# A change to a kernel

A Trainium2 kernel in raw Bass. Each change is traced through the code before it is run; then its result is given, and at the end why.

## The inputs

The reference program's inputs, by name, type and shape:

~~~text
x: float32 [2, 1024, 256]
cond_2048: float32 [2, 512]
cond_1024: float32 [2, 256]
mask_BxS_ik0: int32 [2, 1024]
mask_BxS_ff1: float32 [2, 1024]
L0_cond_ln_g: float32 [256]
L0_cond_ln_b: float32 [256]
L0_cond_ada_w: float32 [768, 512]
L0_cond_ada_b: float32 [768]
L0_cond_in_proj_w: float32 [1024, 256]
L0_cond_conv_w: float32 [512, 4]
L0_cond_conv_b: float32 [512]
L0_cond_x_proj_w: float32 [96, 512]
L0_cond_dt_proj_w: float32 [512, 64]
L0_cond_dt_proj_b: float32 [512]
L0_cond_A_log: float32 [512, 16]
L0_cond_D_param: float32 [512]
L0_cond_out_proj_w: float32 [256, 512]
L1_cond_norm1_g: float32 [256]
L1_cond_norm1_b: float32 [256]
L1_cond_norm2_g: float32 [256]
L1_cond_norm2_b: float32 [256]
L1_cond_Wx: float32 [512, 256]
L1_cond_bx: float32 [512]
L1_cond_Wz: float32 [512, 256]
L1_cond_bz: float32 [512]
L1_cond_Wf: float32 [256, 512]
L1_cond_bf: float32 [256]
L1_cond_Wada: float32 [768, 512]
L1_cond_bada: float32 [768]
L1_cond_Wc1: float32 [512, 512]
L1_cond_bc1: float32 [512]
L1_cond_Wc2: float32 [512, 512]
L1_cond_bc2: float32 [512]
L1_cond_Wdbc1: float32 [96, 512]
L1_cond_Wdt1: float32 [512, 64]
L1_cond_bdt1: float32 [512]
L1_cond_Alog1: float32 [512, 16]
L1_cond_Dp1: float32 [512]
L1_cond_Wdbc2: float32 [96, 512]
L1_cond_Wdt2: float32 [512, 64]
L1_cond_bdt2: float32 [512]
L1_cond_Alog2: float32 [512, 16]
L1_cond_Dp2: float32 [512]
L2_cond_norm_scale: float32 [256]
L2_cond_norm_bias: float32 [256]
L2_cond_Wq: float32 [256, 256]
L2_cond_bq: float32 [256]
L2_cond_Wk: float32 [256, 256]
L2_cond_bk: float32 [256]
L2_cond_Wv: float32 [256, 256]
L2_cond_bv: float32 [256]
L2_cond_film_emb_W: float32 [512, 512]
L2_cond_film_emb_b: float32 [512]
L2_cond_film_norm_scale: float32 [256]
L2_cond_film_norm_bias: float32 [256]
L2_cond_film_out_W: float32 [256, 256]
L2_cond_film_out_b: float32 [256]
L3_cond_norm_w: float32 [256]
L3_cond_norm_b: float32 [256]
L3_cond_q_w: float32 [256, 256]
L3_cond_q_b: float32 [256]
L3_cond_k_w: float32 [256, 256]
L3_cond_k_b: float32 [256]
L3_cond_v_w: float32 [256, 256]
L3_cond_v_b: float32 [256]
L3_cond_emb_w: float32 [512, 512]
L3_cond_emb_b: float32 [512]
L3_cond_sb_norm_w: float32 [256]
L3_cond_sb_norm_b: float32 [256]
L3_cond_out_w: float32 [256, 256]
L3_cond_out_b: float32 [256]
~~~

## The kernel

This version passes the check below. Parts that the changes do not touch are left out, as marked.

~~~python
import concourse.bass as bass
import concourse.mybir as mybir
from concourse.alu_op_type import AluOpType as ALU
from contextlib import ExitStack
F32 = mybir.dt.float32
BF16 = mybir.dt.bfloat16
I32 = mybir.dt.int32
ACT = mybir.ActivationFunctionType
AX = mybir.AxisListType
P = 128
BATCH = 2
SEQ = 1024
D = 256
# ... lines 14 to 17 left out
HEADS = 16
HD = D // HEADS
# ... lines 20 to 22 left out
TT = SEQ // P
TC = 512
CHUNKS = SEQ // TC
# ... lines 26 to 46 left out
WA_Q, WA_K, WA_V, WA_O, NWA = 0, KD * D, 2 * KD * D, 3 * KD * D, 4 * KD * D
TERMS = [(0, 0), (0, 1), (1, 0), (1, 1), (0, 2), (2, 0)]
K_MAX = len(TERMS) * HD + 3
K_EXP = K_MAX + 3
MASKED = -1000000.0
# ... lines 52 to 58 stand in the diff
NEVER = -1e30
STAGES = [("ada", 0, len(ADA_PIECES[0]))]
for _b in range(BATCH):
    STAGES += [("0xT", _b, 4), ("0in", _b, 16), ("0xp", _b, 2), ("0dt", _b, 8)]
    if _b == 0:
# ... lines 64 to 89 left out
def build(nc, x, cond_t, cols_in, rows_in, ada_w, ada_b, w0, w1, wdt, w23, mask2_row, mask2_col, mask3_row, mask3_col,
          out):
    ctx = ExitStack()
    with ctx:
        def sb(name, shape, dt=F32):
            return ctx.enter_context(nc.sbuf_tensor(name, shape, dt))
        def sem(name):
            return ctx.enter_context(nc.semaphore(name))
        xt = sb("xt", [P, BATCH * TT, D])
        xn_next = sb("xn_next", [P, TT, D])
        slots = sb("slots", [P, 5, KE * SEQ])
        wl1 = sb("wl1", [P, max(NW1, 4 * TT * D)])
        wdts = sb("wdts", [RANK, 3, DI])
        wl23 = sb("wl23", [P, 2, NWA])
# ... lines 104 to 109 left out
        bcs = sb("bcs", [3 * 2 * NS, SEQ], BF16)
        ident = sb("ident", [P, P])
# ... lines 112 to 128 left out
        psum = ctx.enter_context(nc.psum_tensor("psum", [P, 8, 512], F32))
        scr_ada = nc.dram_tensor("scr_ada", [BATCH, NADA], F32)
        scr_qk = nc.dram_tensor("scr_qk", [BATCH, 2, 3, D, SEQ], BF16)
        scr_mask = nc.dram_tensor("scr_mask", [BATCH, 3, SEQ], BF16)
        scr_max = nc.dram_tensor("scr_max", [JOBS, 3, UNITS, P], BF16)
        A, B, C, E, F = range(5)
# ... lines 135 to 152 left out
        xp_out = hflat[0:XP, 0:SEQ]
        xp_late = ada[:, :, :].rearrange("p b n -> p (b n)")[0:XP, 0:SEQ]
        dt_low, bc_raw, bc_rest = xp_out[0:RANK, :], xp_out[RANK:XP, :], hflat[RANK:XP, SEQ:2 * SEQ]
        bc_hi = hflat[RANK:XP, 2 * SEQ:2 * SEQ + SEQ // 2].bitcast(BF16)
        bc_mid = hflat[RANK:XP, 2 * SEQ + SEQ // 2:3 * SEQ].bitcast(BF16)
        SCANS = [("0", 0, 0, C, False), ("0", 1, 0, C, False)]
        for b in range(BATCH):
            SCANS += [("1", b, 1, C, False), ("1", b, 2, F, True)]
# ... lines 161 to 188 left out
        ld_stack = [sem(f"ld_stack{n}") for n in range(QUADS)]
        ld_max = [sem(f"ld_max{n}") for n in range(QUADS)]
        scored, maxed = sem("scored"), sem("maxed")
        max_found, max_turned, max_read = sem("max_found"), sem("max_turned"), sem("max_read")
        max_split, max_stored = sem("max_split"), sem("max_stored")
        v3_ready, quads_clear, v_quad_ready = sem("v3_ready"), sem("quads_clear"), sem("v_quad_ready")
        shifted, exped, weighed_v = sem("shifted"), sem("exped"), sem("weighed_v")
        o_out, o_turned, inverted, normalized = sem("o_out"), sem("o_turned"), sem("inverted"), sem("normalized")
        class Layer2:
            def __init__(self, areas, scalars, head_scalars):
# ... lines 199 to 205 left out
                self.never = areas[5][:, KD * P:KD * P + SEQ]
# ... lines 207 to 211 left out
        L2 = [Layer2([slots[:, n, h * half_slot:(h + 1) * half_slot] for n, h in halves], small[:, 0:3 * KD], gain[:, :]),
# ... lines 213 to 215 left out
        def part(flat, dims, **kw):
            return flat.rearrange(dims, **kw)
        x3 = [part(wl1[:, 0:2048], "p (i d) -> p i d", i=TT), xn_next[:, :, :]]
        x3T = [part(a, "p (k t) -> p k t", k=KD) for a in (wl1[:, 2048:4096], slots[:, E, 0:2048])]
        q3T = [part(a, "p (k t) -> p k t", k=KD) for a in (wl1[:, 4096:6144], slots[:, E, 2048:4096])]
        k3T = part(wl1[:, 6144:8192], "p (k t) -> p k t", k=KD)
        v3 = [part(hflat[:, b * 2048:(b + 1) * 2048], "p (i d) -> p i d", i=TT) for b in range(BATCH)]
        rest3 = wl1[:, 0:2048]
        q_parts = [slots[:, F, n * 1024:n * 1024 + 1024].bitcast(BF16) for n in range(3)]
        k_parts = [slots[:, F, 3072:4096].bitcast(BF16), wl1[:, 2048:3072].bitcast(BF16), wl1[:, 3072:4096].bitcast(BF16)]
        stacks = [slots[:, n, :].bitcast(BF16).rearrange("p (s h t) -> p s h t", s=2, h=QH) for n in range(QUADS)]
        y3 = [part(wl1[:, b * 2048:(b + 1) * 2048], "p (i d) -> p i d", i=TT) for b in range(BATCH)]
        h3T = [part(wl1[:, a:a + 2048], "p (k t) -> p k t", k=KD) for a in (4096, 6144)]
# ... lines 229 to 235 stand in the diff
        max_parts = [shift[0:UNITS, P:P + 64].bitcast(BF16), shift[0:UNITS, P + 64:2 * P].bitcast(BF16),
                     heads[0:UNITS, 0:64].bitcast(BF16)]
        inv3 = head_scale[:, :].rearrange("p (i h) -> p i h", i=TT)
        def sync_layer2(sp):
            for b in range(BATCH):
                sp.dma_start(L2[b].mask, mask2_row[b:b + 1, :].to_broadcast([P, SEQ])).then_inc(ld_mask2, 16)
        def sync_mask3(sp):
            for b in range(BATCH):
                if b:
                    sp.wait_ge(mask_split, b)
                sp.dma_start(bc_raw, mask3_row[b:b + 1, :].to_broadcast([XP - RANK, SEQ])).then_inc(ld_mask3, 16)
# ... lines 247 to 250 left out
        def sync_layer3(sp):
# ... lines 252 to 258 left out
            def load_stack(job):
                b, quad = job // QUADS, job % QUADS
                for r, pair in enumerate(TERMS):
                    for side in range(2):
                        src = scr_qk[b, side, pair[side]].rearrange("(g h d) t -> g d h t", g=QUADS, d=HD)[quad]
                        sp.dma_start(stacks[quad][r * HD:(r + 1) * HD, side], src).then_inc(ld_stack[quad], 16)
                mask_src = scr_mask[b].rearrange("r (o t) -> r o t", o=1).to_broadcast([3, QH, SEQ])
                sp.dma_start(stacks[quad][K_MAX - 3:K_MAX, 1], mask_src).then_inc(ld_stack[quad], 16)
            def load_max(job):
# ... lines 268 to 271 left out
                quad = job % QUADS
                sp.dma_start(stacks[quad][K_MAX:K_EXP, 0], scr_max[job].rearrange("r (h i) n -> r h (i n)", i=TT)).then_inc(ld_max[quad], 16)
            store_parts(0)
            sp.wait_ge(ones_set, 1)
            for job in range(QUADS - 1):
                load_stack(job)
            store_parts(1)
            sp.wait_ge(ones_set, 2)
            load_stack(QUADS - 1)
            load_max(0)
            for job in range(JOBS):
# ... lines 283 to 289 stand in the diff
            def state(n, k):
                pool.wait_ge(c_out, cc * NS + n + 1)
                for p in range(PAIRS):
                    if c < CHUNKS - 1:
# ... lines 294 to 297 left out
                    pool.tensor_tensor(h, h, cbuf[:, k:k + 1, :].to_broadcast([P, 2, TC]), ALU.mult).then_inc(weighed, 1)
            with pool.Fori(0, NS // 2) as i:
                for k in range(2):
                    state(i * 2 + k, k)
        def pool_norms(pool, b):
            pool.wait_ge(x1_normalized, b + 1)
            pool.tensor_tensor(x1, x1, per_column(gain[:, :]), ALU.mult).then_inc(pool_step, 1)
# ... lines 305 to 307 left out
            pool.tensor_tensor(xn_next[:, :, :], xn_next[:, :, :], per_column(rows[:, R_G2:R_G2 + D]), ALU.mult).then_inc(pool_step, 1)
            pool.wait_ge(pool_step, 2 * b + 2)
            pool.tensor_tensor(xn_next[:, :, :], xn_next[:, :, :], per_column(rows[:, R_B2:R_B2 + D]), ALU.add).then_inc(xn_ready, 1)
        def pool_attention(pool):
            pool.wait_ge(x_updated, 3 * BATCH)
            pool.memset(slots[96:K_EXP, A:E, :], TWO_ONES).then_inc(ones_set, 1)
            pool.wait_ge(ones_set, 1)
            pool.wait_ge(qk_split, 2 * BATCH)
            pool.memset(slots[96:K_EXP, E:E + 1, :], TWO_ONES).then_inc(ones_set, 1)
            pool.wait_ge(ones_set, 2)
            for n in range(2):
                ins = pool.memset(v_quad[n], 0.0)
            ins.then_inc(quads_clear, 1)
            pool.wait_ge(quads_clear, 1)
            for n in range(2):
                ins = pool.memset(v_quad[n][:, :, :, HD:HD + 1], 1.0)
            ins.then_inc(quads_clear, 1)
            for job in range(JOBS):
                b, quad = job // QUADS, job % QUADS
                pool.wait_ge(v3_ready, b + 1)
# ... lines 328 to 334 stand in the diff
            w2, w3 = (wl23[:, n, :].rearrange("p (w k m) -> p w k m", w=4, k=KD) for n in range(2))
            for b in range(BATCH):
                if b:
                    pe.wait_ge(xn_ready, 2 * BATCH + b + 1)
# ... lines 339 to 343 left out
            for b in range(BATCH):
                pe.wait_ge(kn_ready, b + 1)
                g = FIRST["2k", b]
                for pair in range(TT // 2):
                    ps = bank(g)
                    for q in range(2):
                        t0 = (pair * 2 + q) * P
                        for k in range(KD):
                            last = pe.transpose(ps[:, q * D + k * P:q * D + (k + 1) * P], L2[b].kT[:, k, t0:t0 + P], ident[:, :])
                    last.then_inc(prod, 1)
                    g += 1
            for b in range(BATCH):
# ... lines 356 to 358 left out
                for k in range(KD):
                    for i in range(TT):
                        last = pe.matmul(ps[:, k * P:(k + 1) * P], L2[b].v[:, i, k * P:(k + 1) * P],
                                         L2[b].k[:, i, k * P:(k + 1) * P], start=i == 0, stop=i == TT - 1)
                last.then_inc(prod, 1)
# ... lines 364 to 366 left out
            for b in range(BATCH):
# ... lines 368 to 370 left out
                for pair in range(TT // 2):
                    ps = bank(g)
                    for q in range(2):
                        t0 = (pair * 2 + q) * P
                        for k in range(KD):
                            last = pe.matmul(ps[:, q * D + k * P:q * D + (k + 1) * P], L2[b].qT[:, k, t0:t0 + P],
                                             L2[b].outer[:, k, :], start=True, stop=True)
                    last.then_inc(prod, 1)
# ... lines 379 to 385 stand in the diff
                pe.wait_ge(evac, FIRST["3qT", b])
                project(FIRST["3qT", b], w3[:, 0], x3T[b], KD, KD)
# ... lines 388 to 475 stand in the diff
                pe.wait_ge(h_ready, n * BATCH + b + 1)
                to_wide(FIRST[layer + "hT", b], h[b])
                pe.wait_ge(evac, FIRST[layer + "hT", b] + 4)
                to_tokens(FIRST[layer + "out", b], hT[b], w, KD)
        def scalar_attention(act, move, wide_out, tokens_out, project_out, deviation, load_table):
# ... lines 481 to 487 left out
            load_table(ACT.Exp)
            for b in range(BATCH):
                act.wait_ge(q_shifted, b + 1)
                act.activation(L2[b].q_flat, L2[b].q_flat, ACT.Exp).then_inc(q_exp, 1)
                act.wait_ge(k_masked, b + 1)
                for k in range(KD):
                    ins = act.activation(L2[b].kT[:, k, :], L2[b].kT[:, k, :], ACT.Exp, bias=L2[b].k_neg_max[:, k:k + 1],
                                         accum_out=L2[b].k_den[:, k:k + 1])
                ins.then_inc(k_exp, 1)
            for b in range(BATCH):
                tokens_out(FIRST["2k", b], L2[b].k)
            for b in range(BATCH):
                g = FIRST["2m", b]
                move(g, L2[b].outer, psum[:, g % 8, 0:KD * P].rearrange("p (k e) -> p k e", k=KD))
            for b in range(BATCH):
                wide_out(FIRST["2qT", b], L2[b].qT)
# ... lines 504 to 510 stand in the diff
                    for half in range(2):
                        at = half * 512
                        act.wait_ge(prod, g + 1)
                        act.activation(hi[:, mt, at:at + 512], psum[:, g % 8, :], ACT.Identity, bias=cols[:, bias + mt:bias + mt + 1])
                        move(g, dst[:, mt, at:at + 512], bias=cols[:, bias + mt:bias + mt + 1])
# ... lines 516 to 518 left out
            for b in range(BATCH):
                wide_out(FIRST["3xT", b], x3T[b])
                if b:
                    act.wait_ge(parts_stored, 96 * b)
                split_out(FIRST["3qT", b], q3T[b], q_parts[0], C_BQ3)
                tokens_out(FIRST["3v", b], v3[b])
                if b:
                    act.wait_ge(qk_split, 2 * b)
# ... lines 527 to 539 stand in the diff
            for b in range(BATCH):
                load_table(ACT.Silu)
                act.wait_ge(h_conditioned, n * BATCH + b + 1)
                act.activation(h[b], h[b], ACT.Silu).then_inc(h_ready, 1)
                wide_out(FIRST[layer + "hT", b], hT[b])
# ... lines 545 to 547 left out
        def vector_attention(dve, link, normalize, condition, affine, shift_queries):
# ... lines 549 to 560 left out
            dve.sem_inc(rows_used, 1)
# ... lines 562 to 568 left out
            for b in range(BATCH):
                dve.tensor_scalar(L2[b].never, L2[b].mask, 1.0, NEVER, ALU.is_equal, ALU.mult)
            for b in range(BATCH):
# ... lines 572 to 576 left out
                dve.tensor_tensor(m.v, m.v, per_token(keep2[:, b * TT:(b + 1) * TT]), ALU.mult).then_inc(v_ready, 1)
                dve.wait_ge(evac, FIRST["2kT", b] + 4)
                link(dve.tensor_tensor(m.kT, m.kT, m.never.rearrange("p (o t) -> p o t", o=1).to_broadcast([P, KD, SEQ]), ALU.add))
                dve.tensor_reduce(m.k_neg_max, m.kT, AX.X, ALU.max, negate=True).then_inc(k_masked, 1)
            for b in range(BATCH):
                m = L2[b]
                dve.wait_ge(k_exp, b + 1)
                link(dve.reciprocal(m.k_inv, m.k_den))
                for k in range(KD):
                    ins = dve.tensor_scalar(m.kT[:, k, :], m.kT[:, k, :], m.k_inv[:, k:k + 1], None, ALU.mult)
                ins.then_inc(kn_ready, 1)
                dve.wait_ge(q_exp, b + 1)
                link(dve.tensor_reduce(m.head_inv, by_head(m.q), AX.X, ALU.add))
                link(dve.reciprocal(m.head_inv, m.head_inv))
                dve.tensor_tensor(by_head(m.q), by_head(m.q), over_head(m.head_inv), ALU.mult).then_inc(qn_ready, 1)
            for b in range(BATCH):
                dve.wait_ge(evac, FIRST["2m", b] + 1)
                dve.tensor_tensor(L2[b].outer, L2[b].outer, heads[:, :].rearrange("p (o e) -> p o e", o=1).to_broadcast([P, KD, P]),
                                  ALU.mult).then_inc(outer_ready, 1)
# ... lines 596 to 603 stand in the diff
                    dve.wait_ge(ld_rows, 48)
                    dve.wait_ge(ld_adarows, 128)
                affine(x3[b], R_NG).then_inc(xn_ready, 1)
            for b in range(BATCH):
                for side, (src, parts) in enumerate(((q3T[b], q_parts), (k3T, k_parts))):
# ... lines 609 to 611 left out
                    flat = src.rearrange("p k t -> p (k t)")
                    link(dve.tensor_tensor(rest3, flat, parts[0], ALU.subtract))
                    link(dve.tensor_copy(parts[1], rest3))
                    dve.tensor_tensor(parts[2], rest3, parts[1], ALU.subtract).then_inc(qk_split, 1)
                    dve.wait_ge(qk_split, 2 * b + side + 1)
# ... lines 617 to 637 stand in the diff
                    dve.wait_ge(max_stored, 48 * job)
                link(dve.tensor_copy(max_parts[0], neg_max))
# ... lines 640 to 667 stand in the diff
        def over_head(v):
            return v.rearrange("p (n o) -> p n o", o=1).to_broadcast([P, TT * HEADS, HD])
        block = ctx.enter_context(nc.Block())
        @block.sync
        def _(sp):
# ... lines 673 to 676 left out
            def load_conditioning(n):
                sp.dma_start(adab[n], ada_b[:, parts[n]].to_broadcast([BATCH, parts[n].stop - parts[n].start])).then_inc(ld_ada[n], 16)
# ... lines 679 to 686 left out
            sp.dma_start(rows[:, :], rows_in[0:1, :].to_broadcast([P, NROWS])).then_inc(ld_rows, 16)
# ... lines 688 to 691 left out
            def load_rows(layer):
                sp.dma_start(rows[:, :], rows_in[layer - 1:layer, :].to_broadcast([P, NROWS])).then_inc(ld_rows, 16)
            def load_conditioning_rows(layer, dst):
                for b in range(BATCH):
                    src = scr_ada[b:b + 1, ADA0[layer]:ADA0[layer] + ADA[layer]]
                    sp.dma_start(dst[:, b, 0:ADA[layer]], src.to_broadcast([P, ADA[layer]])).then_inc(ld_adarows, 16)
# ... lines 698 to 708 left out
            sp.dma_start(wl23[:, 0, :], w23[:, 0, :]).then_inc(ld_w23, 16)
# ... lines 710 to 714 left out
            sp.dma_start(wl23[:, 1, :], w23[:, 1, :]).then_inc(ld_w23, 16)
# ... lines 716 to 724 left out
        def _(pool):
            pool.memset(ident[:, :], 0.0).then_inc(made, 1)
# ... lines 727 to 729 left out
            pool.affine_select(out=ident[:, :], in_=ident[:, :], compare_op=ALU.not_equal, fill=1.0, base=0,
                               pattern=[[-1, P]], channel_multiplier=1).then_inc(made, 1)
            for part in range(3):
                pool.affine_select(out=pick[:, :], in_=pick[:, :], compare_op=ALU.not_equal, fill=1.0,
                                   base=-2 * NS * part, pattern=[[-1, 2 * NS]], channel_multiplier=1).then_inc(made, 1)
                pool.wait_ge(made, 5 + part)
            by_head = heads[:, :].rearrange("p (j d) -> p j d", d=HD)
            pool.affine_select(out=by_head, in_=by_head, compare_op=ALU.is_ge, fill=0.0, base=0,
                               pattern=[[-HD, P // HD], [0, HD]], channel_multiplier=1).then_inc(made, 1)
            pool.wait_ge(made, 8)
            pool.affine_select(out=by_head, in_=by_head, compare_op=ALU.is_ge, fill=0.0, base=HD - 1,
                               pattern=[[HD, P // HD], [0, HD]], channel_multiplier=-1).then_inc(made, 1)
            pool.wait_ge(made, 9)
            pool.memset(eps[:, :], EPS).then_inc(consts_ready, 1)
            for s in range(len(SCANS)):
                if s in (1, 2):
                    pool_norms(pool, s - 1)
                _, _, _, slot, _ = SCANS[s]
                for e in range(KE // 2, KE):
                    pool.wait_ge(dt_ready, s * KE + e + 1)
                    pool.tensor_tensor(chan(E)[:, e, :], chan(A)[:, e, :], chan(slot)[:, e, :], ALU.mult).then_inc(w_late, 1)
# ... lines 751 to 754 left out
        def _(pe):
# ... lines 756 to 759 left out
            def to_wide(g, src):
                for k in range(KD):
                    for half in range(2):
                        ps = bank(g)
                        for q in range(4):
                            last = pe.transpose(ps[:, q * P:(q + 1) * P], src[:, half * 4 + q, k * P:(k + 1) * P], ident[:, :])
                        last.then_inc(prod, 1)
                        g += 1
            def project(g, w, src, m_tiles, k_tiles, m=P):
                for mt in range(m_tiles):
                    for half in range(2):
                        ps = bank(g)
                        for k in range(k_tiles):
                            last = pe.matmul(ps[0:m, :], w[:, k, mt * m:(mt + 1) * m], src[:, k, half * 512:half * 512 + 512],
                                             start=k == 0, stop=k == k_tiles - 1)
                        last.then_inc(prod, 1)
                        g += 1
            def to_tokens(g, src, w, k_tiles):
                for pair in range(TT // 2):
                    ps = bank(g)
                    for q in range(2):
                        t0 = (pair * 2 + q) * P
                        for k in range(k_tiles):
                            last = pe.matmul(ps[:, q * D:(q + 1) * D], src[:, k, t0:t0 + P], w[:, k, :],
                                             start=k == 0, stop=k == k_tiles - 1)
                    last.then_inc(prod, 1)
                    g += 1
            def conditioning(n):
                pe.wait_ge(ld_ada[n], 32)
                for g, (at, size) in enumerate(ADA_PIECES[n]):
                    ps = bank(FIRST["ada", n] + g)
                    for k in range(KE):
                        a0 = at - ADA0[n]
                        last = pe.matmul(ps[0:BATCH, 0:size], sct[:, k, :], adaw[n][:, k, a0:a0 + size], start=k == 0, stop=k == KE - 1)
                    last.then_inc(prod, 1)
# ... lines 795 to 817 left out
            def chunk(s, c):
                _, b, which, slot, backward = SCANS[s]
                cc = s * CHUNKS + c
                at = (CHUNKS - 1 - c if backward else c) * TC
                def spread(n, c=c):
                    cc = s * CHUNKS + c
                    at = (CHUNKS - 1 - c if backward else c) * TC
# ... lines 825 to 827 left out
                    for half in range(2):
                        row = pick[:, half * NS + n:half * NS + n + 1] if isinstance(n, int) else \
                            pick[:, bass.ds(n + half * NS, 1)]
                        last = pe.matmul(psum[:, 4 + half, :], row.to_broadcast([96, P]), bcs[:, at:at + TC],
                                         start=True, stop=True)
                    last.then_inc(bcast, 1)
# ... lines 834 to 910 left out
        def _(act):
            steps = [0]
            def link(ins):
                steps[0] += 1
                ins.then_inc(act_step, 1)
                act.wait_ge(act_step, steps[0])
            def move(g, dst, src=None, func=ACT.Identity, **kw):
                act.wait_ge(prod, g + 1)
                ps = psum[:, g % 8, :] if src is None else src
                act.activation(dst, ps, func, **kw).then_inc(evac, 1)
# ... lines 921 to 948 left out
            def scan_inputs(s, b, xp, dt, c_dtb):
# ... lines 950 to 955 left out
                for step in range(KE + 1):
                    if step < KE:
                        project_out(FIRST[dt, b] + 2 * step, chan(A)[:, step:step + 1, :], 1, bias=c_dtb + step)
                    if step:
                        e = step - 1
                        act.wait_ge(abs_ready, s * KE + e + 1)
                        act.activation(tmp[:, e, :], tmp[:, e, :], ACT.Exp).then_inc(exp_ready, 1)
# ... lines 963 to 974 left out
            def chunk(s, c):
                _, b, which, slot, backward = SCANS[s]
                cc = s * CHUNKS + c
                at = (CHUNKS - 1 - c if backward else c) * TC
# ... lines 979 to 981 left out
                def state(n, k, first):
# ... lines 983 to 987 left out
                    act.activation(cbuf[:, k, :], psum[:, 5, :], ACT.Identity).then_inc(c_out, 1)
                    for e in range(KE):
# ... lines 990 to 998 left out
                        act.activation(psum[:, 6 + e % 2, :], dt[:, e, at:at + TC], ACT.Exp, scale=a).then_inc(decay, 1)
# ... lines 1000 to 1003 left out
                def sums_out(c):
                    cc = s * CHUNKS + c
                    at = (CHUNKS - 1 - c if backward else c) * TC
                    act.wait_ge(summed, (cc + 1) * NS * KE)
                    for e in range(KE):
                        act.activation(chan(slot)[:, e, at:at + TC], psum[:, e, :], ACT.Identity).then_inc(y_out, 1)
# ... lines 1010 to 1026 left out
            act.activation(cols[:, C_A:C_A + KE * NS], cols[:, C_A:C_A + KE * NS], ACT.Exp).then_inc(cols_ready, 1)
            act.activation(cols[:, C_A1:C_A1 + 2 * KE * NS], cols[:, C_A1:C_A1 + 2 * KE * NS], ACT.Exp).then_inc(cols_ready, 1)
# ... lines 1029 to 1067 left out
        def _(dve):
            steps = [0]
            def link(ins):
                steps[0] += 1
                ins.then_inc(dve_step, 1)
                dve.wait_ge(dve_step, steps[0])
            norms = [0]
            def normalize(src, dst, signal=None):
                norms[0] += 1
                for i in range(TT):
                    last = dve.bn_stats(stats[:, i, :], src[:, i, :])
                link(last)
                for i in range(TT):
                    last = dve.bn_aggr(mv[:, i, :], stats[:, i, :])
                last.then_inc(var_ready, 1)
                dve.wait_ge(std_ready, norms[0])
                link(dve.reciprocal(rstd[:, :], std[:, :]))
                for i in range(TT):
                    last = dve.tensor_scalar(dst[:, i, :], src[:, i, :], mv[:, i, 0:1], rstd[:, i:i + 1], ALU.subtract, ALU.mult)
                if signal is None:
                    link(last)
                else:
                    last.then_inc(signal, 1)
# ... lines 1091 to 1121 left out
            def scan_inputs(s, b, xp, dt, slot):
# ... lines 1123 to 1127 left out
                for e in range(KE):
                    dve.wait_ge(evac, FIRST[dt, b] + 2 * e + 2)
                    dve.scalar_tensor_tensor(tmp[:, e, :], v[:, e, :], -1.0, v[:, e, :], ALU.mult, ALU.min).then_inc(abs_ready, 1)
# ... lines 1131 to 1133 left out
                for e in range(KE // 2):
                    dve.wait_ge(dt_ready, s * KE + e + 1)
                    dve.tensor_tensor(tmp[:, e, :], v[:, e, :], src[:, e, :], ALU.mult).then_inc(w_ready, 1)
# ... lines 1137 to 1141 left out
            def chunk(s, c):
                backward = SCANS[s][4]
                cc = s * CHUNKS + c
                at = (CHUNKS - 1 - c if backward else c) * TC
                w = chan(E)
                way = slice(None, None, -1) if backward else slice(None)
                def load(n, k, p, c=c):
                    cc = s * CHUNKS + c
                    at = (CHUNKS - 1 - c if backward else c) * TC
# ... lines 1151 to 1155 left out
                    dve.tensor_tensor(hbuf[:, k, 2 * p:2 * p + 2, :], w[:, 2 * p:2 * p + 2, at:at + TC],
                                      psum[:, 4, :].rearrange("p (o t) -> p o t", o=1).to_broadcast([P, 2, TC]),
                                      ALU.mult).then_inc(dbu, 1)
                def scan(n, k, p):
                    dve.wait_ge(dbu, n * PAIRS + (cc * NS * PAIRS + p + 1))
                    for e in (2 * p, 2 * p + 1):
# ... lines 1162 to 1167 left out
                        dve.tensor_tensor_scan(h, psum[:, 6 + e % 2, way], h, start, ALU.mult, ALU.add).then_inc(scanned, 1)
# ... lines 1169 to 1192 left out
            for which in range(3):
                for e in range(KE):
                    col = (C_D if which == 0 else C_D1 + (which - 1) * KE) + e
                    last = dve.tensor_scalar(diag_d[:, which, e, :], ident[:, :], cols[:, col:col + 1], None, ALU.mult)
            last.then_inc(a_ready, 1)
# ... lines 1198 to 1228 left out
            for b in range(BATCH):
# ... lines 1230 to 1233 left out
                for e in range(KE):
                    dve.wait_ge(evac, FIRST["0in", b] + 2 * e + 2)
                    for tap in range(CONV):
                        wcol = cols[:, C_CONVW + e * CONV + CONV - 1 - tap:C_CONVW + e * CONV + CONV - tap]
                        if tap == 0:
                            last = dve.tensor_scalar(u[:, e, :], xi[:, e, :], wcol, None, ALU.mult)
                        else:
                            last = dve.scalar_tensor_tensor(u[:, e, tap:SEQ], xi[:, e, 0:SEQ - tap], wcol, u[:, e, tap:SEQ],
# ... lines 1242 to 1244 left out
                    last.then_inc(conv_ready, 1)
# ... lines 1246 to 1248 left out
                for e in range(KE):
                    dve.wait_ge(y_out, ((b + 1) * CHUNKS - 1) * KE + e + 1)
                    dve.tensor_tensor(chan(C)[:, e, :], chan(C)[:, e, :], chan(B)[:, e, :], ALU.mult).then_inc(gated, 1)
# ... lines 1252 to 1254 left out
                ins = dve.tensor_tensor(xb, xb, ssm, ALU.add)
                ins.then_inc(x_updated, 1)
# ... lines 1257 to 1356 left out
~~~

## The check

Each version is built for the chip and then run in the instruction-level simulator with its race detector on. The run must end, and the outputs must be finite and agree with the reference within bounds. A version can fail by a data race, a semaphore race, a deadlock, NaN or inf, wrong values, a read of memory that it has not written, or a refusal by the build. The simulator fills memory that was never written with NaN and refuses most reads of bytes that still belong to an earlier tile.

## Change 1, to the kernel above

~~~diff
--- before.py
+++ after.py
@@ -52,7 +52,7 @@
 QH = 4
 QUADS = HEADS // QH
 JOBS = BATCH * QUADS
-LEAD = TT + 2
+LEAD = TT + 3
 UNITS = QH * TT
 LOADS = 2 * len(TERMS) + 1
 TWO_ONES = 1.0019378662109375
@@ -229,7 +229,9 @@
         v_quad = [part(wl1[:, a:a + 1024], "p (i h c) -> p i h c", i=TT, h=QH) for a in (4096, 5120)]
         oT = wl1[:, 6144:7168]
         o3 = [tok(F, b) for b in range(BATCH)]
-        probs = slots[:, F, :].rearrange("p (n t) -> p n t", n=4)
+        probs = [[slots[:, F, h * SEQ:(h + 1) * SEQ] for h in range(QH)],
+                 [part(xn_next[:, :, :], "p i d -> p (i d)")[:, h * SEQ:(h + 1) * SEQ] for h in range(2)] +
+                 [wl23[:, 0, h * SEQ:(h + 1) * SEQ] for h in range(2)]]
         half_max = gain[:, 0:2 * UNITS].rearrange("p (a u) -> p a u", a=2)
         row_max, neg_max = gain[:, 2 * UNITS:3 * UNITS], gain[0:UNITS, P:2 * P]
         max_rest = shift[0:UNITS, 0:P]
@@ -283,7 +285,7 @@
                 if job + 1 < JOBS:
                     load_max(job + 1)
                 if job + QUADS < JOBS:
-                    sp.wait_ge(shifted, (job + 1) * UNITS)
+                    sp.wait_ge(shifted, (job + 1) * 2 * UNITS)
                     load_stack(job + QUADS)
         def pool_chunk(pool, s, c):
             cc = s * CHUNKS + c
@@ -328,7 +330,7 @@
                 if job == 0:
                     pool.wait_ge(quads_clear, 2)
                 if job >= 2:
-                    pool.wait_ge(weighed_v, (job - 1) * UNITS + 4)
+                    pool.wait_ge(weighed_v, (job - 1) * TT)
                 pool.tensor_copy(v_quad[job % 2][:, :, :, 0:HD],
                                  v3[b].rearrange("p i (g h d) -> p i g h d", g=QUADS, d=HD)[:, :, quad]).then_inc(v_quad_ready, 1)
         def tensor_attention(pe, bank, to_wide, project, to_tokens):
@@ -379,7 +381,6 @@
                     g += 1
             film_products(pe, "2", 0, [m.y for m in L2], [m.hT for m in L2], w2[:, 3], to_wide, to_tokens)
             pe.wait_ge(ld_w23, 32)
-            pe.sem_inc(weighed_v, 4)
             for b in range(BATCH):
                 pe.wait_ge(xn_ready, 3 * BATCH + b + 1)
                 to_wide(FIRST["3xT", b], x3[b])
@@ -388,88 +389,80 @@
                 to_tokens(FIRST["3v", b], x3T[b], w3[:, 2], KD)
                 project(FIRST["3kT", b], w3[:, 1], x3T[b], KD, KD)
             pe.wait_ge(evac, FIRST["3hT", 0])
-            def max_tile(job, i, n, banks):
+            def max_tile(job, i, n):
                 st, h, half = stacks[job % QUADS], n // 2, n % 2
-                lhs = st[0:K_MAX, 0, h, bass.ds(i * P, P)] if not isinstance(i, int) else st[0:K_MAX, 0, h, i * P:(i + 1) * P]
-                pe.wait_ge(maxed, i * (2 * QH) + (job * 2 * UNITS + n + 5 - banks))
-                pe.matmul(psum[:, 8 - banks + n % banks, :], lhs, st[0:K_MAX, 1, h, half * 512:half * 512 + 512],
-                          start=True, stop=True).then_inc(scored, 1)
+                f = job * 2 * UNITS + i * 2 * QH + n
+                if f >= 4:
+                    pe.wait_ge(maxed, f - 3)
+                if job and i == 0 and n == 3:
+                    pe.wait_ge(max_read, job)
+                pe.matmul(psum[:, 4 + n % 4, :], st[0:K_MAX, 0, h, i * P:(i + 1) * P],
+                          st[0:K_MAX, 1, h, half * 512:half * 512 + 512], start=True, stop=True).then_inc(scored, 1)
             def start_max(job):
                 pe.wait_ge(ld_stack[job % QUADS], 16 * LOADS * (job // QUADS + 1))
-                if job:
-                    pe.wait_ge(max_read, job)
             def turn_max(job):
                 pe.wait_ge(max_found, job + 1)
-                pe.transpose(psum[0:UNITS, 6, 0:P], row_max, ident[:, :]).then_inc(max_turned, 1)
-            def scores(job, i, h):
-                st = stacks[job % QUADS]
-                lhs = st[0:K_EXP, 1, h, bass.ds(i * P, P)] if not isinstance(i, int) else st[0:K_EXP, 1, h, i * P:(i + 1) * P]
-                pe.wait_ge(exped, i * QH + (job * UNITS + h + 1))
-                for half in range(2):
-                    last = pe.matmul(psum[:, 2 + h % 2 * 2 + half, :], lhs, st[0:K_EXP, 0, h, half * 512:half * 512 + 512],
-                                     start=True, stop=True)
-                last.then_inc(shifted, 1)
-            def first_scores(job):
-                pe.wait_ge(ld_max[job % QUADS], 16 * (job // QUADS + 1))
-                scores(job, 0, 0)
-                scores(job, 0, 1)
-            def weigh(job, i, h, half):
-                if half == 0:
-                    if i == 0 and h == 0:
+                pe.transpose(psum[0:UNITS, 7, 0:P], row_max, ident[:, :]).then_inc(max_turned, 1)
+            def group(job, a, ip):
+                return (job * 2 + a) * (TT // 2) + ip
+            def score(job, a, ip, u):
+                st, (il, h) = stacks[job % QUADS], divmod(u, QH)
+                i, n = ip * 2 + il, group(job, a, ip) * 2 * QH + u
+                if n >= 3:
+                    pe.wait_ge(exped, n - 2)
+                pe.matmul(psum[:, 1 + n % 3, :], st[0:K_EXP, 1, h, i * P:(i + 1) * P],
+                          st[0:K_EXP, 0, h, a * 512:a * 512 + 512], start=True, stop=True).then_inc(shifted, 1)
+            def weigh(job, a, ip):
+                g = group(job, a, ip)
+                if ip == 0:
+                    if a == 0:
                         pe.wait_ge(v_quad_ready, job + 1)
-                        pe.wait_ge(normalized, job + 1)
-                    pe.wait_ge(exped, job * UNITS + i * QH + h + 3)
-                ins = pe.matmul(psum[h * 32:h * 32 + 32, half, :], v_quad[job % 2][:, i, h, :],
-                                probs[:, h, half * 512:half * 512 + 512], start=i == 0, stop=i == TT - 1)
-                if half:
-                    ins.then_inc(weighed_v, 1)
-            def max_tiles(job, tiles):
-                start_max(job)
-                with pe.Fori(0, tiles) as i:
-                    for n in range(2 * QH):
-                        max_tile(job, i, n, 4)
-            max_tiles(0, TT)
-            turn_max(0)
-            max_tiles(1, LEAD - TT)
-            pe.wait_ge(maxed, LEAD * 2 * QH + 4)
-            first_scores(0)
-            for job in range(JOBS):
-                for i in range(TT):
-                    max_job, max_i = divmod(job * TT + i + LEAD, TT)
-                    ahead, turn = max_job < JOBS, max_i == 0 and max_job <= JOBS
-                    half_tiles = iter(range(2 * QH))
-                    def find(count):
-                        if ahead:
-                            for _ in range(count):
-                                max_tile(max_job, max_i, next(half_tiles), 2)
+                    if job or a:
+                        pe.wait_ge(normalized, job * 2 + a)
+                pe.wait_ge(exped, (g + 1) * 2 * QH)
+                for il in range(2):
                     for h in range(QH):
-                        later = i + (h + 2) // QH
-                        if not (turn and h == 0):
-                            find(1)
-                        if later < TT:
-                            scores(job, later, (h + 2) % QH)
-                        if turn and h == 0:
-                            turn_max(max_job - 1)
-                            weigh(job, i, 0, 0)
-                            if ahead:
-                                start_max(max_job)
-                                find(2)
-                            continue
-                        find(1)
-                        if h == 0:
-                            weigh(job, i, 0, 0)
-                        else:
-                            if h == 1:
-                                weigh(job, i, 0, 1)
-                            weigh(job, i, h, 0)
-                            weigh(job, i, h, 1)
-                if job + 1 < JOBS:
-                    first_scores(job + 1)
-                pe.wait_ge(o_out, job + 1)
-                for i in range(TT):
-                    last = pe.transpose(psum[:, i // 4, i % 4 * P:(i % 4 + 1) * P], oT[:, i * P:(i + 1) * P], ident[:, :])
+                        last = pe.matmul(psum[h * 32:h * 32 + 32, 0, :], v_quad[job % 2][:, ip * 2 + il, h, :],
+                                         probs[g % 2][h][:, il * 512:il * 512 + 512], start=ip == 0 and il == 0,
+                                         stop=ip == TT // 2 - 1 and il == 1)
+                last.then_inc(weighed_v, 1)
+            def turn_out(n):
+                pe.wait_ge(o_out, n + 1)
+                for i in range(4):
+                    last = pe.transpose(psum[:, 0, i * P:(i + 1) * P], oT[:, i * P:(i + 1) * P], ident[:, :])
                 last.then_inc(o_turned, 1)
-            pe.wait_ge(normalized, JOBS + 1)
+            start_max(0)
+            for i in range(TT):
+                for n in range(2 * QH):
+                    max_tile(0, i, n)
+            start_max(1)
+            for i in range(LEAD - TT):
+                for n in range(2 * QH):
+                    if i == 0 and n == 2:
+                        turn_max(0)
+                    max_tile(1, i, n)
+            for g in range(JOBS * TT):
+                half, ip = divmod(g, TT // 2)
+                job, a = divmod(half, 2)
+                max_job, max_i = divmod(g + LEAD, TT)
+                if ip == 0 and a == 0:
+                    pe.wait_ge(ld_max[job % QUADS], 16 * (job // QUADS + 1))
+                if max_job < JOBS and max_i == 0:
+                    start_max(max_job)
+                for u in range(2 * QH):
+                    if max_i == 0 and u == 2 and max_job <= JOBS:
+                        turn_max(max_job - 1)
+                    score(job, a, ip, u)
+                    if max_job < JOBS:
+                        max_tile(max_job, max_i, u)
+                    if u == QH - 1 and g:
+                        half_before, ip_before = divmod(g - 1, TT // 2)
+                        weigh(half_before // 2, half_before % 2, ip_before)
+                if ip == 0 and half:
+                    turn_out(half - 1)
+            weigh(JOBS - 1, 1, TT // 2 - 1)
+            turn_out(2 * JOBS - 1)
+            pe.wait_ge(normalized, 2 * JOBS)
             film_products(pe, "3", 1, y3, h3T, w3[:, 3], to_wide, to_tokens)
         def film_products(pe, layer, n, h, hT, w, to_wide, to_tokens):
             for b in range(BATCH):
@@ -504,7 +497,6 @@
             for b in range(BATCH):
                 tokens_out(FIRST["2y", b], L2[b].y)
             film_moves(act, "2", 0, [m.y for m in L2], [m.hT for m in L2], [m.o for m in L2], wide_out, tokens_out, deviation, load_table)
-            act.sem_inc(exped, 2)
             def split_out(g, dst, hi, bias):
                 hi = part(hi, "p (k t) -> p k t", k=KD)
                 for mt in range(KD):
@@ -527,13 +519,13 @@
                 split_out(FIRST["3kT", b], k3T, k_parts[0], C_BK3)
             load_table(ACT.Exp)
             act.wait_ge(parts_stored, 96 * BATCH)
-            for job in range(JOBS):
-                with act.Fori(0, TT) as i:
-                    for h in range(QH):
-                        act.wait_ge(shifted, i * QH + (job * UNITS + h + 1))
-                        act.wait_ge(weighed_v, i * QH + (job * UNITS + h + 1))
-                        act.activation(probs[:, h, :], psum[:, 2 + h % 2 * 2:4 + h % 2 * 2, :].rearrange("p a t -> p (a t)"),
-                                       ACT.Exp).then_inc(exped, 1)
+            for g in range(JOBS * TT):
+                if g >= 2:
+                    act.wait_ge(weighed_v, g - 1)
+                for u in range(2 * QH):
+                    n, (il, h) = g * 2 * QH + u, divmod(u, QH)
+                    act.wait_ge(shifted, n + 1)
+                    act.activation(probs[g % 2][h][:, il * 512:il * 512 + 512], psum[:, 1 + n % 3, :], ACT.Exp).then_inc(exped, 1)
             film_moves(act, "3", 1, y3, h3T, o3, wide_out, tokens_out, deviation, load_table)
         def film_moves(act, layer, n, h, hT, o, wide_out, tokens_out, deviation, load_table):
             deviation()
@@ -596,8 +588,6 @@
             dve.wait_ge(evac, FIRST["2y", BATCH - 1] + 4)
             film("2", 0, [m.y for m in L2], [m.o for m in L2])
             dve.sem_inc(rows_used, 1)
-            dve.sem_inc(maxed, 4)
-            dve.sem_inc(normalized, 1)
             for b in range(BATCH):
                 normalize(xt[:, b * TT:(b + 1) * TT, :], x3[b])
                 if b == 0:
@@ -617,21 +607,20 @@
                 token_mask = m3c[:, b * TT:(b + 1) * TT].rearrange("p (i o) -> p i o", o=1).to_broadcast([P, TT, D])
                 link(dve.tensor_tensor(v3[b], v3[b], per_column(rows[:, R_BV:R_BV + D]), ALU.add))
                 dve.tensor_tensor(v3[b], v3[b], token_mask, ALU.mult).then_inc(v3_ready, 1)
-            def max_tiles(job, start, stop, banks):
-                with dve.Fori(start, stop) as i:
-                    for h in range(QH):
-                        for half in range(2):
-                            dve.wait_ge(scored, i * (2 * QH) + (job * 2 * UNITS + 2 * h + half + 1))
-                            dve.tensor_reduce(half_max[:, half, bass.ds(i + h * TT, 1)], psum[:, 8 - banks + (2 * h + half) % banks, :],
-                                              AX.X, ALU.max).then_inc(maxed, 1)
+            def max_half(job, i, n):
+                if job and i == 0 and n == 0:
+                    dve.wait_ge(max_found, job)
+                dve.wait_ge(scored, job * 2 * UNITS + i * 2 * QH + n + 1)
+                at = i + n // 2 * TT
+                dve.tensor_reduce(half_max[:, n % 2, at:at + 1], psum[:, 4 + n % 4, :], AX.X, ALU.max).then_inc(maxed, 1)
             def close_max(job):
-                dve.wait_ge(maxed, (job + 1) * 2 * UNITS + 4)
+                dve.wait_ge(maxed, (job + 1) * 2 * UNITS)
                 if job:
                     dve.wait_ge(max_turned, job)
                 dve.tensor_tensor(row_max, half_max[:, 0, :], half_max[:, 1, :], ALU.max).then_inc(max_found, 1)
             def split_max(job):
                 dve.wait_ge(max_turned, job + 1)
-                ins = dve.tensor_scalar(neg_max, psum[0:UNITS, 6, 0:P], -1.0, None, ALU.mult)
+                ins = dve.tensor_scalar(neg_max, psum[0:UNITS, 7, 0:P], -1.0, None, ALU.mult)
                 ins.then_inc(max_read, 1)
                 dve.wait_ge(max_read, job + 1)
                 if job:
@@ -640,28 +629,45 @@
                 link(dve.tensor_tensor(max_rest, neg_max, max_parts[0], ALU.subtract))
                 link(dve.tensor_copy(max_parts[1], max_rest))
                 dve.tensor_tensor(max_parts[2], max_rest, max_parts[1], ALU.subtract).then_inc(max_split, 1)
-            max_tiles(0, 0, TT, 4)
+            def take_out(n):
+                dve.wait_ge(weighed_v, (n + 1) * (TT // 2))
+                dve.tensor_copy(oT[:, 0:512], psum[:, 0, :]).then_inc(o_out, 1)
+            def divide_out(n):
+                b, quad, i0 = n // 2 // QUADS, n // 2 % QUADS, n % 2 * 4
+                dve.wait_ge(o_turned, n + 1)
+                sums = psum[:, 0, :].rearrange("p (i h c) -> p i h c", h=QH, c=32)
+                inv = inv3[:, 0:4, :]
+                dve.reciprocal(inv, sums[:, :, :, HD:HD + 1].rearrange("p i h o -> p i (h o)")).then_inc(inverted, 1)
+                dve.wait_ge(inverted, n + 1)
+                dst = y3[b].rearrange("p i (g h d) -> p i g h d", g=QUADS, d=HD)[:, i0:i0 + 4, quad]
+                dve.tensor_tensor(dst, sums[:, :, :, 0:HD], inv.rearrange("p i (h o) -> p i h o", o=1)
+                                  .to_broadcast([P, 4, QH, HD]), ALU.mult).then_inc(normalized, 1)
+            for i in range(TT):
+                for n in range(2 * QH):
+                    max_half(0, i, n)
             close_max(0)
-            split_max(0)
-            max_tiles(1, 0, LEAD - TT, 4)
-            for job in range(JOBS):
-                b, quad = job // QUADS, job % QUADS
-                if job + 1 < JOBS:
-                    max_tiles(job + 1, LEAD - TT, TT, 2)
-                    close_max(job + 1)
-                    split_max(job + 1)
-                if job + 2 < JOBS:
-                    max_tiles(job + 2, 0, LEAD - TT, 2)
-                dve.wait_ge(weighed_v, (job + 1) * UNITS + 4)
-                dve.tensor_copy(oT, psum[:, 0:2, :].rearrange("p a t -> p (a t)")).then_inc(o_out, 1)
-                dve.wait_ge(o_turned, job + 1)
-                sums = psum[:, 0:2, :].rearrange("p a (i h c) -> p (a i) h c", h=QH, c=32)
-                dve.reciprocal(inv3, sums[:, :, :, HD:HD + 1].rearrange("p i h o -> p i (h o)")).then_inc(inverted, 1)
-                dve.wait_ge(inverted, job + 1)
-                dst = y3[b].rearrange("p i (g h d) -> p i g h d", g=QUADS, d=HD)[:, :, quad]
-                dve.tensor_tensor(dst, sums[:, :, :, 0:HD], inv3.rearrange("p i (h o) -> p i h o", o=1)
-                                  .to_broadcast([P, TT, QH, HD]), ALU.mult).then_inc(normalized, 1)
-            dve.wait_ge(normalized, JOBS + 1)
+            for i in range(LEAD - TT):
+                for n in range(2 * QH):
+                    if i == 0 and n == 3:
+                        split_max(0)
+                    max_half(1, i, n)
+            for g in range(JOBS * TT):
+                half, ip = divmod(g, TT // 2)
+                max_job, max_i = divmod(g + LEAD, TT)
+                if max_i == 0 and max_job <= JOBS:
+                    close_max(max_job - 1)
+                for n in range(2 * QH):
+                    if max_i == 0 and n == 3 and max_job <= JOBS:
+                        split_max(max_job - 1)
+                    if ip == 0 and half and n == QH + 1:
+                        take_out(half - 1)
+                    if ip == 1 and half and n == 2:
+                        divide_out(half - 1)
+                    if max_job < JOBS:
+                        max_half(max_job, max_i, n)
+            take_out(2 * JOBS - 1)
+            divide_out(2 * JOBS - 1)
+            dve.wait_ge(normalized, 2 * JOBS)
             film("3", 1, y3, o3)
         def by_head(t):
             return t.rearrange("p i (h d) -> p (i h) d", d=HD)
~~~

### Trace

1. The diff, hunk by hunk.
   - `LEAD` goes from 10 to 11 (TT=8, QH=4, UNITS=32, JOBS=8).
   - `probs` becomes two sets of four [P,1024] areas: slot F, and `xn_next` plus `wl23[:, 0]`.
   - sync: the `shifted` threshold becomes 64 per job.
   - pool: the `weighed_v` threshold becomes `(job - 1) * TT`.
   - The four priming `sem_inc`s (`weighed_v`, `exped`, `maxed`, `normalized`) go.
   - PE: loops unrolled. Weighing uses bank 0, scores banks 1-3, max tiles banks 4-7, the turned maximum bank 7.
   - ACT: 64 groups of 8 exps, each [P,512].
   - DVE: `max_half`, `take_out` and `divide_out` are interleaved over g.

2. Sizes and names. `slots[:, F, :]` has four 1024-wide pieces, as before. `xn_next` is 8*256 = 2048 per partition, so two pieces fit. NWA = 4*2*256 = 2048, so `wl23[:, 0, 0:2048]` holds the other two. No tensor grows.

3. Who still needs `xn_next` and `wl23[:, 0]` when ACT first writes set 1 (g=1)? `x3[1]` is `xn_next`; its printed late reader is `to_wide(FIRST["3xT", 1], x3[1])`. ACT's `wide_out(FIRST["3xT", b], ...)` goes through `prod` waits earlier in the same stream, so those transposes are complete. DVE's `affine(x3[b])` precedes them through `xn_ready`. `wl23[:, 0]` is `w2`, last read with `w2[:, 3]` in layer 2's film products, also before those `prod` counts. Later PE code uses `w3`, that is `wl23[:, 1]`. Film 3 is handed `y3`, `h3T` and `o3`, none in the new areas. Part of `film` is left out; nothing printed reads the old bytes again.

4. Slot F: `q_parts` and `k_parts[0]` lie there, and `act.wait_ge(parts_stored, 96 * BATCH)` still precedes the first exp.

5. Score ring. For group g, n = 8g+u and the bank is 1+n%3. n=3 waits `exped` 1, the exp of n=0 in the same bank; n=511 waits 509, the exp of n=508. ACT waits `shifted` n+1. The first three need no wait of their own because `pe.wait_ge(evac, FIRST["3hT", 0])` stands ahead. Operands are [102,128] and [102,512] into one fp32 bank, which is legal. Columns `a * 512` are queries and rows are keys of tile i, so the halves are right.

6. Probs reuse. ACT at g waits `weighed_v` g-1, so groups 0..g-2 are weighed and set g%2 is free. `weigh(g-1)` waits `exped` 8g. Can this lock? In loop g, score u=3 needs `exped` 8g+1, which needs `weighed_v` g-1. That came from `weigh(g-2)` in loop g-1, already issued. `weigh(g-1)` needs exps whose scores are all issued. There is no cycle.

7. Accumulation. Group index (job*2+a)*4+ip covers key tiles 2ip and 2ip+1. Start is at ip=0, il=0 for each h, stop at ip=3, il=1. Each h writes its own 32 partitions of bank 0. The Trainium skill's PSUM page states that the zero region is bank times written quadrants, so one head's start does not clear another's bits.

8. Max tiles. f = 64*job+8i+n, and f mod 4 = n mod 4. `maxed` f-3 means tile f-4, same bank, was reduced. f=4 waits 1; f=511 waits 508. The prologue does job 0 and tiles 0..2 of job 1; g=0 gives divmod(11,8) = (1,3), continuous. g=52 gives (7,7), the last.

9. Bank 7 is shared with the turned maximum. At job 1, i=0: PE issues tiles n=0,1, then `turn_max(0)` waits `max_found` 1, which follows `maxed` 64, so bank 7's last reduce is done. Tile n=3 waits `max_read` 1. DVE reduces n=0..2, then `split_max(0)` waits `max_turned`, then reads. PE reaches tile 2 without needing the split: f=66 waits `maxed` 63. The order agrees on both sides. For g=5 (job 2) the pattern is the same. At g=53, (8,0), DVE closes and splits job 7 and PE turns it; no tile follows.

10. `half_max` and `row_max` reuse. Job j's first reduce waits `max_found` j, so the combining read is over. `close_max(j)` waits `max_turned` j, so PE finished reading the old `row_max`. The split's `max_stored` 48*j needs `load_max(j-1)`. Sync issues it in iteration j-2, behind `shifted` (j-2)*64. For j=3 that is 64, reached in g=7 while the split is at g=21. The body of `load_max` is partly left out.

11. Output of a half, n=0. At g=4 PE issues `weigh` of group 3 at u=3. DVE's `take_out(0)` stands before its n=5 reduce and waits `weighed_v` 4. DVE has by then reduced n=0..4, so PE tile u=7 (needs tile u=4 reduced) can issue, and PE gets to `turn_out(0)`, waiting `o_out` 1. At g=5 DVE does n=0,1, then `divide_out(0)` on `o_turned` 1.
   g=5 is also a max boundary. PE needs `max_found` 2 at u=2, given by `close_max(1)` at the head of DVE's g=5. PE tile u=3 needs `max_read` 2, from the split after `divide_out(0)`, which needs an already issued turn and u=2's transpose. Only then does `weigh` of group 4 wait `normalized` 1. All served.

12. Bank 0 and `oT`. The transposes overwrite bank 0 after the copy (`o_out`); the next half's start matmul waits `normalized`, after both DVE reads. The next `take_out` overwrites `oT` after DVE passed `o_turned`. `inv` is rewritten after `o_turned` n+1, which lies behind PE's wait on `normalized` n, so even without relying on DVE's order the old read is over.

13. Shapes. `psum[:, 0, :]` splits to [P,4,4,32]; `inv` is [P,4,4]; `dst` is [P,4,4,16] at `i0` = 0 or 4. With n=15: b=1, quad=3, i0=4. Both tensor inputs of the multiply are one PSUM and one SBUF, within the PSUM page's limit of one PSUM input.

14. Other consumers of the renumbered counts. Per job `shifted` gains 2*4*8 = 64, matching sync's `2 * UNITS`. `load_stack(4)` waits 64 and is needed at g=21, when job 0's scores ended at g=7. `weighed_v` gains 8 per job; pool's job 2 waits 8, so `v_quad[0]` is free. The last thresholds are `weighed_v` 64 and `normalized` 16, both reached. The removed priming increments belong to the old offsets +4, +2, +4 and +1, and no rewritten wait keeps one.

15. Tail. After g=63 PE weighs group 63 (`exped` 512) and turns half 15; DVE takes and divides it. `film_products` waits `normalized` 16. Banks 1-3 are covered by `exped` 512, bank 0 by `normalized`, banks 4-6 by `max_found` 8. Bank 7's last read is closed by DVE's own `wait_ge(max_read, 8)` before its later `normalized` increments. `o3` in slot F is written only after those products, behind the last weighing.

16. Weighing. No fault was found in counts, banks, shapes or order. The riskiest new access is the second `probs` set over `x3[1]` and `w2`; ACT's earlier `prod` waits in `wide_out(FIRST["3xT", b], x3T[b])` close it. Bank 7's sharing is next, closed by the `max_read` wait at n=3. The residue of doubt is the left-out parts of `film` and `load_max`. The forecast is a pass.

Verdict before the run: it passes the check (chance of passing: 88 in 100).

### Result

The version passed the check. It also gave the right result on a Trainium2 chip.

## Why change 1 passed

A near version failed with a data race:

~~~text
PsumBankConflict: PSUM bank conflict (core 0): PE WRITE(psum) and the earlier DVE READ(psum) both use PSUM bank 0, partitions 0-31, and nothing orders them: the earlier instruction is DVE instruction #1912 and engine PE is only synchronized with DVE instructions through #1909.
Prior Instruction I-13388 : DVE Reciprocal wait:S[o_turned]>=2 out=[dt.float32@head_scale_set:[[32, 128], [1, 16]]] in=[dt.float32@psum_set+16:[[4096, 128], [32, 16]]]  update:S[inverted]++1
[cut]
~~~

From that version to this one:

~~~diff
--- before.py
+++ after.py
@@ -589,5 +589,4 @@
             film("2", 0, [m.y for m in L2], [m.o for m in L2])
             dve.sem_inc(rows_used, 1)
-            dve.sem_inc(normalized, 1)
             for b in range(BATCH):
                 normalize(xt[:, b * TT:(b + 1) * TT, :], x3[b])
~~~

Bank 0 was the tightest place: PE weighs into it, and DVE's `take_out` and `divide_out` read it. What keeps it right is `pe.wait_ge(normalized, job * 2 + a)`, with `normalized` starting at zero and raised once by each `divide_out`. At half 2 the wait is for 2, which needs `divide_out(1)` complete.

The near version differs by `dve.sem_inc(normalized, 1)`. That one extra count lets `divide_out(0)` alone meet the wait for 2. The message names the reciprocal with `S[o_turned]>=2`, which is `divide_out(1)`, against a PE write to bank 0, partitions 0-31; likely the head 0 matmul of `weigh(1, 0, 0)`, issued in g=9 at u=3. The max tile just before it waits for the reduce of g=8, n=7. DVE then runs two more reduces (n=0, 1) and the reciprocal, which fits #1909 and #1912.

Half 1 escaped there because at g=5 the max tile n=3 waits `max_read` 2, and `split_max(1)` follows `divide_out(0)` on DVE.

The deciding rule is in the message and the Trainium skill's PSUM page: two engines on one bank and quadrant must be ordered. The old kernel's priming was sound because its wait was `pe.wait_ge(normalized, job + 1)`.

The trace in hindsight. The forecast was right. Step 12 decided it ("the next half's start matmul waits `normalized`"), together with step 14, which checked that no rewritten wait keeps a priming offset.

Step 11 is false in one count: "PE tile u=7 (needs tile u=4 reduced)". The wait is `maxed` f-3, which covers tile f-4, so u=7 needs u=3 reduced. The conclusion stands, since DVE has reduced n=0..4 by then. Step 10's "behind `shifted` (j-2)*64" also fails for j=7: sync waits on `shifted` only while `job + QUADS < JOBS`, so its last such wait is for 256, not 320. That wait is weaker, and the conclusion stands.

Steps 3 and 10 rested partly on left-out lines of `film` and `load_max`; the pass settles those doubts for the simulator, and the chip run gave the right result.

To carry over. When a rewrite renumbers semaphore thresholds, check that each priming increment is dropped or kept with the offset in its waits, and test a later trip too, since another wait can hide the slip in the first.
